# A change to a kernel

A Trainium2 kernel in raw Bass. Each change is traced through the code before it is run; then its result is given, and at the end why.

## The inputs

From the reference program:

~~~python
kernel_name = 'mk_perceiver_d1_seqx_r8_8704a6'
~~~

The reference program's inputs, by name, type and shape:

~~~text
x: float32 [1, 64, 256]
ctx_2048: float32 [1, 6272, 256]
L0_xattn_Wq: float32 [256, 256]
L0_xattn_Wk: float32 [256, 256]
L0_xattn_Wv: float32 [256, 256]
L0_attn_wq_codes: float32 [256, 2048]
L0_attn_wq_scales: float32 [8, 2048]
L0_attn_bq: float32 [2048]
L0_attn_wk_codes: float32 [256, 2048]
L0_attn_wk_scales: float32 [8, 2048]
L0_attn_bk: float32 [2048]
L0_attn_wv_codes: float32 [256, 2048]
L0_attn_wv_scales: float32 [8, 2048]
L0_attn_bv: float32 [2048]
L0_attn_wo_codes: float32 [2048, 256]
L0_attn_wo_scales: float32 [64, 256]
L0_attn_bo: float32 [256]
L0_ffn_gate_w: float32 [8, 256]
L0_ffn_gate_bias: float32 [8]
L0_ffn_shared_gw: float32 [704, 256]
L0_ffn_shared_dw: float32 [256, 352]
L0_ffn_up_w: float32 [8, 352, 256]
L0_ffn_down_w: float32 [8, 256, 176]
~~~

## The kernel

This version passes the check below. Parts that the changes do not touch are left out, as marked.

~~~python
from contextlib import ExitStack
import concourse.bass as bass
from concourse import mybir
F32 = mybir.dt.float32
F32R = mybir.dt.float32r
F16 = mybir.dt.float16
U32 = mybir.dt.uint32
ACT = mybir.ActivationFunctionType
ALU = mybir.AluOpType
AX_X = mybir.AxisListType.X
P = 128
N = 64
D = 256
DC = D // P
M = 6272
T = M // P
XH, XD = 32, 8
PAIRS = XH // 2
TERMS = 3
ROWS = TERMS * XD
RT = P // 2
PR = 2 * ROWS
KC = PAIRS * RT // P
VW = 2 * XD + 1
CT = 32
CG = P // CT
HALF = N * XH // 2
SH, SD = 16, 128
HJ = SH // 2
HB = HJ // 2
FEAT = SH * SD
QB = 32
WS = 1024
RING = 2
NSL = DC * FEAT // WS
NB = D // QB
NQKV = 3 * NSL
UNITS = 4 * NSL
E, TOPK, H, HS = 8, 2, 176, 352
HC = H // 2
NR = E // 2 + 1
U = 8
PROJ, KV, TR, PV = 5, 4, 3, -1
FIRST, LAST = -(PROJ + 1), T - PV
HEAD = KV
LOOP0 = 1 - PV
ITERS = (T - PROJ - 1 - LOOP0) // U
LOOP1 = LOOP0 + ITERS * U
LAG = 7
DEQ0, DEQ = 3, 3
LN_EPS, RMS_EPS = 1e-5, 1e-6
class Tile:
    def __init__(self, i, c):
        self.i, self.c = i, c
    def ahead(self, k):
        return Tile(self.i, self.c + k)
    def exists(self):
        return self.i is not None or 0 <= self.c < T
    def slot(self, n):
        return self.c % n
    def count(self, per=1, plus=0):
        at = per * self.c + plus
        if self.i is None:
            return at if at > 0 else None
        return self.i * (U * per) + at
    def landed(self):
        n = (self.c // 4 + 1) * 16
        return n if self.i is None else self.i * (16 * U // 4) + n
def steps(engine, body, after):
    for c in range(FIRST, LOOP0):
        body(Tile(None, c))
        if c in after:
            after[c]()
    with engine.Fori(0, ITERS) as i:
        for j in range(U):
            body(Tile(i, LOOP0 + j))
    for c in range(LOOP1, LAST + 1):
        body(Tile(None, c))
def wait(engine, semaphore, count):
    if count is not None:
        engine.wait_ge(semaphore, count)
def perceiver(nc, x, ctx_t, xwq, xwkv, codes, scales, wo_scales, qkv_bias, bo, gate_w, gate_bias,
              up_w, down_w, eye, expert_ids, pair_heads, out):
    with ExitStack() as stack:
        def sb(name, shape, dt=F32):
            return stack.enter_context(nc.sbuf_tensor(name, shape, dt))
        def sem(name):
            return stack.enter_context(nc.semaphore(name))
        once = {}
        def ready(name):
            if name not in once:
                once[name] = sem(name)
            return once[name]
# ... lines 94 to 97 left out
        eps_rms = sb("eps_rms", [P, 1])
# ... lines 99 to 101 left out
        wkv_hi = sb("wkv_hi", [P, DC, 2 * D], F32R)
        wkv_lo = sb("wkv_lo", [P, DC, 2 * D], F32R)
        w_all = sb("w_all", [P, 4 * NSL, WS])
        s_ring = sb("s_ring", [P, RING, WS])
        bias_t = sb("bias_t", [SD, 3, SH])
        bo_sb = sb("bo_sb", [N, D])
        gate_sb = sb("gate_sb", [P, DC, E])
        gb_sb = sb("gb_sb", [P, E])
        up_sb = sb("up_sb", [P, DC, NR, 2, 2 * H])
        dn_sb = sb("dn_sb", [HC, NR, 2, 2, D])
        ctx_f = sb("ctx_f", [P, 4, DC, P])
        ctx_hi = sb("ctx_hi", [P, 2, DC, P], F32R)
        ctx_lo = sb("ctx_lo", [P, 2, DC, P], F32R)
        k_sq = sb("k_sq", [P, 2, D])
        k_ss = sb("k_ss", [P, 2, XH])
        k_ln = sb("k_ln", [P, 2, XH])
        k_r = sb("k_r", [P, 2, XH])
        k_n = sb("k_n", [P, 2, D])
        k12 = sb("k12", [P, 4, PAIRS, RT], F16)
        v_flat = sb("v_flat", [P, 8 * PAIRS * VW])
        v_sb = v_flat[:].rearrange("p (s r v) -> p s r v", s=8, r=PAIRS)
        kT = sb("kT", [P, 4, KC, P], F16)
        q_blk = sb("q_blk", [P, KC, 2, N], F16)
        blk_mask = sb("blk_mask", [P, 2])
        zeros = sb("zeros", [P, 512], F16)
        room = sb("room", [P, 4 * HALF])
        probs = room[:, 0:4 * HALF].rearrange("p (s h n) -> p s h n", s=2, h=2)
# ... lines 129 to 162 left out
        g_sum = sb("g_sum", [P, 2])
        g_we = sb("g_we", [P, E // 2])
        sig, act_g, hid = (room[:, k * NR * H:(k + 1) * NR * H].rearrange("p (r n) -> p r n", n=H) for k in range(3))
        heT = room[0:HC, 3 * NR * H:3 * NR * H + 2 * NR * P].rearrange("p (r s m) -> p r s m", r=NR, s=2)
        ps = stack.enter_context(nc.psum_tensor("ps", [P, 8, 512], F32))
        ps_scores = [ps[:, 0:2, :], ps[:, 2:4, :]]
        ps_kv = [ps[:, 4, :], ps[:, 5, :]]
        ps_o = ps[:, 6, :]
        ps_oT = ps[0:N, 0:2, :].rearrange("p s (r v) -> p s r v", v=CT)
        ps_qk = [[ps[:, 0, :], ps[:, 2, :]], [ps[:, 1, :], ps[:, 3, :]]]
        ps_qkT = [[ps[:, 6, :], ps[:, 0, :]], [ps[:, 7, :], ps[:, 1, :]]]
        ps_v = [ps[:, 4, :], ps[:, 5, :]]
        ps_s = [ps[:, 2 + s, 0:2 * P] for s in range(2)]
        ps_pT = [ps[:, 6 + s, 0:2 * P] for s in range(2)]
        ps_oTh = [[ps[:, 2 * s + b, 0:HB * N].rearrange("p (j n) -> p j n", n=N) for b in range(2)] for s in range(2)]
        ps_wo, ps_down = ps[:, 7, 0:D], ps[:, 6, 0:D]
        ctx_in = [sem(f"ctx_in{k}") for k in range(4)]
        ctx_hi_done, ctx_lo_done = sem("ctx_hi_done"), sem("ctx_lo_done")
        kv_mm, sq_done, ss_done = sem("kv_mm"), sem("sq_done"), sem("ss_done")
        ln_done, r_done, kn_done = sem("ln_done"), sem("r_done"), sem("kn_done")
        k1_done, k2_done, v_done = sem("k1_done"), sem("k2_done"), sem("v_done")
        keys_in = [sem(f"keys_in{k}") for k in range(4)]
        scores_mm, exp_done, pv_done = sem("scores_mm"), sem("exp_done"), sem("pv_done")
        codes_in = [sem(f"codes_in{k}") for k in range(RING)]
        scales_in = [sem(f"scales_in{k}") for k in range(RING)]
# ... lines 188 to 196 left out
        def key_parts(tile):
            return k12[:, tile.slot(4), :, 0:PR].rearrange("p r (h a d) -> p r h a d", h=2, a=TERMS)
        def key_part(tile, a):
            return key_parts(tile)[:, :, :, a, :]
        block = stack.enter_context(nc.Block())
        @block.sync
        def _(sp):
            sp.dma_start(x_sb[:], x).then_inc(ready("x_in"), 16)
            sp.dma_start(wkv_f[:, 1], xwkv[:, 1]).then_inc(ready("wkv_in1"), 16)
            def load(t):
                if t >= 4:
                    sp.wait_ge(ctx_hi_done, t - 3)
                    sp.wait_ge(ctx_lo_done, t - 3)
                sp.dma_start(ctx_f[:, t % 4], ctx_t[t]).then_inc(ctx_in[t % 4], 16)
            def turn(t):
                sp.wait_ge(k2_done, t + 1)
                if t >= 4:
                    sp.wait_ge(scores_mm, 2 * t - 6)
                rows = k12[:, t % 4].rearrange("p r w -> p (r w)")
                sp.dma_start_transpose(kT[:, t % 4], rows).then_inc(keys_in[t % 4], 16)
            def load_codes(u):
                sp.dma_start(w_all[:, u], codes[:, u]).then_inc(codes_in[u % RING], 16)
            def load_scales(u):
                sp.wait_ge(ring_free[u % RING], u // RING + 1)
                if u < NQKV:
                    sp.dma_start(s_ring[:, u % RING, 0:512], scales[u].unsqueeze(0).to_broadcast(
                        [P // NB, NB, 512])).then_inc(scales_in[u % RING], 16)
                else:
                    sp.dma_start(s_ring[:, u % RING], wo_scales[u - NQKV].unsqueeze(0).to_broadcast(
                        [QB, P // QB, WS])).then_inc(scales_in[u % RING], 16)
            def load_round(r):
                sp.dma_start(up_sb[:, :, r], up_w[:, :, r]).then_inc(ready("up_in"), 16)
                sp.dma_start(dn_sb[:, r], down_w[:, r]).then_inc(ready("down_in"), 16)
            small = ((bias_t[:], qkv_bias), (bo_sb[:], bo.to_broadcast([N, D])), (gate_sb[:], gate_w),
                     (gb_sb[:], gate_bias.to_broadcast([P, E])), (iota[:], expert_ids))
            sp.dma_start(wq_sb[:], xwq).then_inc(ready("wq_in"), 16)
            load(1)
            sp.dma_start(blk_mask[:], pair_heads).then_inc(ready("mask_in"), 16)
            for t in range(2, T + LAG):
                if t >= LAG:
# ... lines 237 to 243 left out
                    load_scales(u)
                if 2 <= t < 2 + len(small):
                    dst, src = small[t - 2]
                    sp.dma_start(dst, src).then_inc(ready("small_in"), 16)
            for r in range(NR):
                load_round(r)
            sp.wait_ge(ready("y"), 1)
            sp.dma_start(out, x_sb[:]).then_inc(ready("out_written"), 16)
            sp.wait_ge(ready("out_written"), 16)
        @block.gpsimd
        def _(pool):
            pool.memset(zeros[:], 0.0).then_inc(ready("zeros"), 1)
            pool.memset(q_room[:, :, PR:RT], 0.0).then_inc(ready("pads"), 1)
            pool.memset(k12[:, :, :, PR:RT], 0.0).then_inc(ready("pads"), 1)
            pool.memset(v_sb[:, :, :, VW - 1], 1.0).then_inc(ready("v_ones"), 1)
            for k in range(RING):
                pool.memset(s_ring[0:1, k, 0:1], 0.0).then_inc(ring_free[k], 1)
            pool.wait_ge(ready("eye_in"), 16)
            nc.gpsimd.tensor_copy(ident16[:], ident[:]).then_inc(ready("ident16"), 1)
            def dequantise(u):
                pool.wait_ge(codes_in[u % RING], (u // RING + 1) * 16)
                pool.wait_ge(scales_in[u % RING], (u // RING + 1) * 16)
                if u < NQKV:
                    w = w_all[:, u].rearrange("p (c n) -> p c n", c=DC)
                    s = s_ring[:, u % RING, 0:512].unsqueeze(1).to_broadcast([P, DC, 512])
                else:
                    w, s = w_all[:, u], s_ring[:, u % RING]
                nc.gpsimd.tensor_tensor(w, w, s, ALU.mult).then_inc(ring_free[u % RING], 1)
            for c in range(FIRST, LAST + 1):
                t = Tile(None, c)
                split, keys = t.ahead(PROJ + 1), t.ahead(TR)
                if split.exists():
                    wait(pool, ctx_hi_done, split.count(plus=1))
                    nc.gpsimd.tensor_tensor(ctx_lo[:, split.slot(2)], ctx_f[:, split.slot(4)],
                                            ctx_hi[:, split.slot(2)].bitcast(F32),
                                            ALU.subtract).then_inc(ctx_lo_done, 1)
                if keys.exists():
                    wait(pool, k1_done, keys.count(plus=1))
                    nc.gpsimd.tensor_tensor(
                        key_part(keys, 2),
                        k_n[:, keys.slot(2)].rearrange("p (r h d) -> p r h d", h=2, d=XD),
                        key_part(keys, 0), ALU.subtract).then_inc(k2_done, 1)
                u, piece = divmod(c - DEQ0, DEQ)
                if 0 <= u < UNITS and piece == 0:
                    dequantise(u)
        def layernorm_act(act, name):
            act.wait_ge(ready(name + "_stats"), 2)
            nc.scalar.activation(rs[:, 0:1], mv[:, 1:2], ACT.Ln, bias=eps_ln[0:N]).then_inc(ready(name + "_ln"), 1)
            act.wait_ge(ready(name + "_ln"), 1)
            nc.scalar.activation(rs[:, 1:2], rs[:, 0:1], ACT.Exp, scale=-0.5).then_inc(ready(name + "_r"), 1)
        @block.scalar
        def _(act):
            nc.scalar.preload_act_table_set("natural_log_exp_and_others")
            act.dma_start(wkv_f[:, 0], xwkv[:, 0]).then_inc(ready("wkv_in0"), 16)
            act.dma_start(ident[:], eye).then_inc(ready("eye_in"), 16)
            act.dma_start(ctx_f[:, 0], ctx_t[0]).then_inc(ctx_in[0], 16)
            act.wait_ge(ready("eps_set"), 2)
            layernorm_act(act, "ln1")
            def rounded_weights(c):
                act.wait_ge(ready(f"wkv_in{c}"), 16)
                nc.scalar.activation(wkv_hi[:, c], wkv_f[:, c], ACT.Copy).then_inc(ready(f"wkv_hi{c}"), 1)
            rounded_weights(0)
            act.wait_ge(ctx_in[0], 16)
            nc.scalar.activation(ctx_hi[:, 0], ctx_f[:, 0], ACT.Copy).then_inc(ctx_hi_done, 1)
            rounded_weights(1)
            def queries_copied():
                act.wait_ge(ready("q_mm"), 1)
                nc.scalar.activation(q_f[:], ps[0:N, 0, 0:D], ACT.Copy).then_inc(ready("q_copied"), 1)
                act.wait_ge(ready("q_copied"), 1)
                nc.scalar.activation(q_sq[:], q_f[:], ACT.Square).then_inc(ready("q_sq"), 1)
            def queries_rms():
                act.wait_ge(ready("q_ss"), 1)
                nc.scalar.activation(q_ss[:, 1], q_ss[:, 0], ACT.Ln, bias=eps_rms[0:N],
                                     scale=1.0 / XD).then_inc(ready("q_ln"), 1)
                act.wait_ge(ready("q_ln"), 1)
                nc.scalar.activation(q_ss[:, 2], q_ss[:, 1], ACT.Exp, scale=-0.5).then_inc(ready("q_r"), 1)
            def exps(t, half):
                wait(act, scores_mm, t.count(2, half + 1))
                wait(act, pv_done, t.count(2, half - 3))
                nc.scalar.activation(probs[:, t.slot(2), half], ps_scores[half].rearrange("p b n -> p (b n)"),
                                     ACT.Exp).then_inc(exp_done, 1)
            def step(t):
                if t.exists():
                    exps(t, 0)
                r = t.ahead(KV)
                if r.exists():
                    a = r.slot(2)
                    wait(act, kv_mm, r.count(plus=1))
                    wait(act, ss_done, r.count(plus=-1))
                    nc.scalar.activation(k_sq[:, a], ps_kv[a][:, 0:D], ACT.Square).then_inc(sq_done, 1)
                if r.i is None and 0 <= r.c < HEAD:
                    nc.scalar.activation(v_sb[:, r.slot(8), :, 0:2 * XD], ps_kv[r.slot(2)][:, D:2 * D].rearrange("p (r v) -> p r v", v=2 * XD),
                                         ACT.Copy).then_inc(v_done, 1)
                if t.exists():
                    exps(t, 1)
                if r.exists():
                    wait(act, ss_done, r.count(plus=1))
                    nc.scalar.activation(k_ln[:, a], k_ss[:, a], ACT.Ln, bias=eps_rms[:],
                                         scale=1.0 / XD).then_inc(ln_done, 1)
                    wait(act, ln_done, r.count(plus=1))
                    wait(act, kn_done, r.count(plus=-1))
                    nc.scalar.activation(k_r[:, a], k_ln[:, a], ACT.Exp, scale=-0.5).then_inc(r_done, 1)
            steps(act, step, {-4: queries_copied, -3: queries_rms})
            layernorm_act(act, "ln2")
            for s in range(2):
                act.wait_ge(qk_mm, 2 * s + 1)
                nc.scalar.activation(qk_sb[:, 0, s], ps_qk[0][s], ACT.Copy).then_inc(q_out, 1)
                act.wait_ge(qk_mm, 2 * s + 2)
                nc.scalar.activation(qk_sb[:, 1, s], ps_qk[1][s], ACT.Copy).then_inc(k_out, 1)
            for s in range(2):
                pairs = slice(2 * s, 2 * s + 2)
                act.wait_ge(att_shifted, s + 1)
                nc.scalar.activation(s_p[:, pairs], s_p[:, pairs], ACT.Exp, scale=float(SD) ** -0.5).then_inc(att_exp, 1)
                act.wait_ge(v_mm, s + 1)
                nc.scalar.activation(v_tok[:, s * 512:(s + 1) * 512], ps_v[s], ACT.Copy).then_inc(v_out, 1)
                act.wait_ge(pT_mm, s + 1)
                nc.scalar.activation(pT[:, pairs], ps_pT[s].rearrange("p (i m) -> p i m", m=P),
                                     ACT.Copy).then_inc(pT_out, 1)
            layernorm_act(act, "ln3")
            act.wait_ge(ready("gate_mm"), 1)
            nc.scalar.activation(g_sc[:], ps[:, 6, 0:E], ACT.Sigmoid).then_inc(ready("gate_scores"), 1)
            def hidden_out(r):
                act.wait_ge(hT_mm, r + 1)
                nc.scalar.activation(heT[:, r], ps[0:HC, r, 0:2 * P].rearrange("p (s m) -> p s m", s=2),
                                     ACT.Copy).then_inc(hT_out, 1)
            for r in range(NR):
                act.wait_ge(up_mm, r + 1)
                nc.scalar.activation(sig[:, r], ps[:, r, 0:H], ACT.Sigmoid).then_inc(sig_done, 1)
                if r >= 2:
                    hidden_out(r - 2)
# ... lines 374 to 396 left out
        def _(dve):
# ... lines 398 to 401 left out
            for c in range(DC):
                dve.wait_ge(ready(f"wkv_hi{c}"), 1)
                nc.vector.tensor_tensor(wkv_lo[:, c], wkv_f[:, c], wkv_hi[:, c].bitcast(F32), ALU.subtract).then_inc(
                    ready(f"wkv_lo{c}"), 1)
            dve.wait_ge(ready("ln1_hT_mm"), 1)
            nc.vector.tensor_copy(hT[:], ps[:, 5, 0:DC * N].rearrange("p (c n) -> p c n", c=DC)).then_inc(
                ready("ln1_hT"), 1)
            qn = q_n[:].rearrange("p (h d) -> p h d", d=XD)
            qp = q_n[:].rearrange("p (r h d) -> p r h d", h=2, d=XD)
            def queries_squared():
                dve.wait_ge(ready("q_sq"), 1)
                nc.vector.tensor_reduce(q_ss[:, 0], q_sq[:].rearrange("p (h d) -> p h d", d=XD), AX_X,
                                        ALU.add).then_inc(ready("q_ss"), 1)
            def queries_split():
                dve.wait_ge(ready("q_r"), 1)
                nc.vector.scalar_tensor_tensor(
                    qn, q_f[:].rearrange("p (h d) -> p h d", d=XD), float(XD) ** -0.5,
                    q_ss[:, 2].unsqueeze(2).to_broadcast([N, XH, XD]), ALU.mult, ALU.mult).then_inc(
                    ready("q_n"), 1)
                dve.wait_ge(ready("q_n"), 1)
                for a in (0, 2):
                    nc.vector.tensor_copy(q_parts[:, :, :, a, :], qp).then_inc(ready("q_parts"), 1)
                dve.wait_ge(ready("q_parts"), 2)
                nc.vector.tensor_tensor(q_parts[:, :, :, 1, :], qp, q_parts[:, :, :, 0, :],
                                        ALU.subtract).then_inc(ready("q_parts"), 1)
            def queries_placed():
                dve.wait_ge(ready("qT_mm"), 1)
                dve.wait_ge(ready("mask_in"), 16)
                q_t = ps[:, 1, :].bitcast(F16)[:, 0:KC * N].rearrange("p (c n) -> p c n", c=KC)
                for s in range(2):
                    nc.vector.tensor_scalar(q_blk[:, :, s], q_t, blk_mask[:, s:s + 1], None,
                                            ALU.mult).then_inc(ready("q_blk"), 1)
            def split_context(t):
                split = t.ahead(PROJ + 1)
                if split.i is None and split.c == 0:
                    return
                if split.exists():
                    a = split.slot(4)
                    n = (split.c // 4 + 1) * 16
                    dve.wait_ge(ctx_in[a], n if split.i is None else split.i * (16 * U // 4) + n)
                    if split.i is None and split.c == 1:
                        dve.wait_ge(ctx_hi_done, 1)
                    wait(dve, kv_mm, split.count(plus=-1))
                    nc.vector.tensor_copy(ctx_hi[:, split.slot(2)], ctx_f[:, a]).then_inc(ctx_hi_done, 1)
            def keys_summed(r):
                wait(dve, sq_done, r.count(plus=1))
                wait(dve, ln_done, r.count(plus=-1))
                nc.vector.tensor_reduce(k_ss[:, r.slot(2)], k_sq[:, r.slot(2)].rearrange(
                    "p (h d) -> p h d", d=XD), AX_X, ALU.add).then_inc(ss_done, 1)
            def values_copied(r):
                wait(dve, kv_mm, r.count(plus=1))
                wait(dve, pv_done, r.count(2, -10))
                if r.i is None and r.c == HEAD:
                    dve.wait_ge(v_done, HEAD)
                nc.vector.tensor_copy(
                    v_sb[:, r.slot(8), :, 0:2 * XD],
                    ps_kv[r.slot(2)][:, D:2 * D].rearrange("p (r v) -> p r v", v=2 * XD)).then_inc(v_done, 1)
            def keys_scaled(r):
                kn = k_n[:, r.slot(2)].rearrange("p (h d) -> p h d", d=XD)
                wait(dve, r_done, r.count(plus=1))
                wait(dve, k2_done, r.count(plus=-1))
                nc.vector.tensor_tensor(
                    kn, ps_kv[r.slot(2)][:, 0:D].rearrange("p (h d) -> p h d", d=XD),
                    k_r[:, r.slot(2)].unsqueeze(2).to_broadcast([P, XH, XD]), ALU.mult).then_inc(kn_done, 1)
                wait(dve, kn_done, r.count(plus=1))
                back = r.ahead(-4)
                if back.exists():
                    dve.wait_ge(keys_in[back.slot(4)], back.landed())
                pairs = k_n[:, r.slot(2)].rearrange("p (r h d) -> p r h d", h=2, d=XD)
                nc.vector.tensor_copy(key_parts(r)[:, :, :, 0:2, :], pairs.unsqueeze(3).to_broadcast(
                    [P, PAIRS, 2, 2, XD])).then_inc(k1_done, 1)
            def step(t):
                r = t.ahead(KV)
                if r.i is None and r.c < HEAD:
                    if r.exists():
                        keys_summed(r)
                    split_context(t)
                    if r.exists():
                        keys_scaled(r)
                else:
                    split_context(t)
                    if r.exists():
                        keys_summed(r)
                        values_copied(r)
                        keys_scaled(r)
            steps(dve, step, {-4: queries_squared, -3: queries_split, -2: queries_placed})
            dve.wait_ge(pv_done, 2 * T)
            nc.vector.tensor_copy(o_sb[:], ps_o).then_inc(ready("o_sb"), 1)
            dve.wait_ge(ready("oT_cross"), 1)
            nc.vector.reciprocal(o_den[:], ps_oT[:, :, :, VW - 1]).then_inc(ready("o_den"), 1)
            dve.wait_ge(ready("o_den"), 1)
            for h in range(2):
                nc.vector.tensor_tensor(
                    o_cat[:, :, h, :], ps_oT[:, h, :, h * XD:(h + 1) * XD],
                    o_den[:, h].unsqueeze(2).to_broadcast([N, PAIRS, XD]), ALU.mult).then_inc(ready("o_cat"), 1)
            dve.wait_ge(ready("o_cat"), 2)
            nc.vector.tensor_tensor(x1[:], x_sb[:], o_cat[:].rearrange("p r h d -> p (r h d)"), ALU.add).then_inc(
# ... lines 499 to 503 left out
            dve.wait_ge(ready("ln2_hT_mm"), 1)
            nc.vector.tensor_copy(hT[:], ps[:, 5, 0:DC * N].rearrange("p (c n) -> p c n", c=DC)).then_inc(
                ready("ln2_hT"), 1)
            def turned(w, s, turned_mm):
                dve.wait_ge(turned_mm, s + 1)
                heads = slice(s * HB, (s + 1) * HB)
                nc.vector.tensor_tensor(
                    qkT[:, w, heads], ps_qkT[w][s].rearrange("p (j b n) -> p j b n", j=HB, b=2),
                    bias_t[:, w].rearrange("p (b j) -> p j b", b=2)[:, heads].unsqueeze(3).to_broadcast([SD, HB, 2, N]),
                    ALU.add).then_inc(biased, 1)
            def shifted(s):
                sc = ps_s[s].rearrange("p (i b k) -> p i b k", i=2, b=2)
                pairs = slice(2 * s, 2 * s + 2)
                dve.wait_ge(att_mm, s + 1)
                nc.vector.tensor_reduce(s_max[:, pairs], sc, AX_X, ALU.max).then_inc(att_max, 1)
                dve.wait_ge(att_max, s + 1)
                nc.vector.tensor_tensor(s_p[:, pairs], sc, s_max[:, pairs].unsqueeze(3).to_broadcast([P, 2, 2, N]),
                                        ALU.subtract).then_inc(att_shifted, 1)
            def normalised(s):
                pairs = slice(2 * s, 2 * s + 2)
                dve.wait_ge(att_exp, s + 1)
                nc.vector.tensor_reduce(s_sum[:, pairs], s_p[:, pairs], AX_X, ALU.add).then_inc(att_sum, 1)
                dve.wait_ge(att_sum, s + 1)
                nc.vector.reciprocal(s_inv[:, pairs], s_sum[:, pairs]).then_inc(att_inv, 1)
                dve.wait_ge(att_inv, s + 1)
                nc.vector.tensor_tensor(s_p[:, pairs], s_p[:, pairs], s_inv[:, pairs].unsqueeze(3).to_broadcast(
                    [P, 2, 2, N]), ALU.mult).then_inc(att_p, 1)
            def values_out(s):
                heads = slice(s * HB, (s + 1) * HB)
                dve.wait_ge(oT_mm, s + 1)
                for b in range(2):
                    nc.vector.tensor_tensor(
                        oT[:, b, heads], ps_oTh[s][b],
                        bias_t[:, 2, b * HJ + s * HB:b * HJ + (s + 1) * HB].unsqueeze(2).to_broadcast([SD, HB, N]),
                        ALU.add).then_inc(oT_out, 1)
# ... lines 539 to 560 left out
            def link(i):
                route[0] += 1
                i.then_inc(r, 1)
                dve.wait_ge(r, route[0])
# ... lines 565 to 593 left out
        def _(pe):
            def transpose_h(name):
                pe.wait_ge(ready(name + "_h"), 1)
                for c in range(DC):
                    last = nc.tensor.transpose(ps[:, 5, c * N:(c + 1) * N], h_sb[:, c * P:(c + 1) * P],
                                               ident[0:N, 0:N])
                last.then_inc(ready(name + "_hT_mm"), 1)
            def keep_busy(n):
                for _ in range(n):
                    nc.tensor.matmul(ps[:, 3, :], zeros[:, 0:P], zeros[:], start=True, stop=True, skip_group_check=True)
            def contract(dst, rhs, **flags):
                for c in range(DC):
                    last = nc.tensor.matmul(dst, hT[:, c, :], rhs(c), start=(c == 0), stop=(c == DC - 1))
                return last
# ... lines 608 to 612 left out
            def queries_mm():
                pe.wait_ge(ready("wq_in"), 16)
                pe.wait_ge(ready("ln1_hT"), 1)
                contract(ps[0:N, 0, 0:D], lambda c: wq_sb[:, c, :]).then_inc(ready("q_mm"), 1)
            def queries_turned():
# ... lines 618 to 624 left out
                last.then_inc(ready("qT_mm"), 1)
            def scores(t, half):
                if half == 0:
                    if t.i is None and t.c == 0:
                        pe.wait_ge(ready("q_blk"), 2)
                        pe.wait_ge(ready("v_ones"), 1)
                    pe.wait_ge(keys_in[t.slot(4)], t.landed())
                wait(pe, exp_done, t.count(2, half - 1))
                for k in range(PAIRS // 2):
                    r = half * PAIRS // 2 + k
                    e, at = k % 2, k // 2 * P
                    rows = slice(e * RT, e * RT + PR)
                    last = nc.tensor.matmul(ps_scores[half][:, e, at:at + P], kT[rows, t.slot(4), r // 2],
                                            q_blk[rows, r // 2].rearrange("p h n -> p (h n)"), start=(k < 2),
                                            stop=(k >= PAIRS // 2 - 2), skip_group_check=True)
                last.then_inc(scores_mm, 1)
            def values(t, half):
                wait(pe, exp_done, t.count(2, half + 1))
                if half == 0:
                    wait(pe, v_done, t.count(plus=1))
                for k in range(PAIRS // 2):
                    r = half * PAIRS // 2 + k
                    j, g = r % CG, r // CG
                    at = k % 2 * 512 + k // 2 * P
                    last = nc.tensor.matmul(ps_o[CT * j:CT * j + VW, g * P:(g + 1) * P], v_sb[:, t.slot(8), r],
                                            probs[:, t.slot(2), half, at:at + P], start=False,
                                            stop=False, skip_group_check=True)
                last.then_inc(pv_done, 1)
            def step(t):
                pv, kv = t.ahead(PV), t.ahead(PROJ)
                for half in range(2):
                    if t.exists():
                        scores(t, half)
                for half in range(2):
                    if pv.exists():
                        values(pv, half)
                if kv.exists():
                    wait(pe, ctx_hi_done, kv.count(plus=1))
                    wait(pe, v_done, kv.count(plus=-1))
                    wait(pe, kn_done, kv.count(plus=-1))
                    a = kv.slot(2)
                    for c in range(DC):
                        if kv.i is None and kv.c == 0:
                            pe.wait_ge(ready(f"wkv_hi{c}"), 1)
                        nc.tensor.matmul(ps_kv[a], ctx_hi[:, a, c], wkv_hi[:, c], start=(c == 0), stop=False)
                        if kv.i is None and kv.c == 0:
                            pe.wait_ge(ready(f"wkv_lo{c}"), 1)
                        nc.tensor.matmul(ps_kv[a], ctx_hi[:, a, c], wkv_lo[:, c], start=False, stop=False)
                    wait(pe, ctx_lo_done, kv.count(plus=1))
                    for c in range(DC):
                        last = nc.tensor.matmul(ps_kv[a], ctx_lo[:, a, c], wkv_hi[:, c], start=False, stop=(c == DC - 1))
                    last.then_inc(kv_mm, 1)
            steps(pe, step, {-5: queries_mm, -2: queries_turned})
            pe.wait_ge(ready("o_sb"), 1)
            for h in range(2):
                for g in range(CG):
                    at = g * P + h * N
                    last = nc.tensor.transpose(ps[0:N, h, g * P:(g + 1) * P], o_sb[:, at:at + N], ident[:])
            last.then_inc(ready("oT_cross"), 1)
# ... lines 684 to 688 left out
            def project(dst, w, s):
                for c in range(DC):
                    for b in range(2):
                        last = nc.tensor.matmul(dst[b * N:(b + 1) * N], hT[:, c, :],
                                                w_all[:, 3 * (2 * b + s) + w, c * 512:(c + 1) * 512],
                                                start=(c == 0), stop=(c == DC - 1), skip_group_check=True)
                return last
            def turn_heads(w, s, copied, done):
                pe.wait_ge(copied, s + 1)
                for j in range(HB):
                    last = nc.tensor.transpose(ps_qkT[w][s][:, j * P:(j + 1) * P],
                                               qk_sb[:, w, s, j * SD:(j + 1) * SD], ident[:])
                last.then_inc(done, 1)
# ... lines 702 to 710 left out
            def turn_probs(s):
                pe.wait_ge(att_p, s + 1)
                for i in range(2):
                    last = nc.tensor.transpose(ps_pT[s][:, i * P:(i + 1) * P],
                                               s_p[:, 2 * s + i].rearrange("p b k -> p (b k)"), ident[:])
                last.then_inc(pT_mm, 1)
# ... lines 717 to 727 left out
            def join_heads(s):
                pe.wait_ge(oT_out, 2 * s + 2)
                for j in range(s * HB, (s + 1) * HB):
                    for b in range(2):
                        last = nc.tensor.matmul(ps_wo[b * N:(b + 1) * N], oT[:, b, j], wo[:, b * HJ + j],
                                                start=(j == 0), stop=(j == HJ - 1), skip_group_check=True)
                return last
# ... lines 735 to 763 left out
            def go_up(r):
                for c in range(DC):
                    for a in range(2):
                        last = nc.tensor.matmul(ps[a * N:(a + 1) * N, r, 0:2 * H], hT[:, c, :], up_sb[:, c, r, a],
                                                start=(c == 0), stop=(c == DC - 1), skip_group_check=True)
                last.then_inc(up_mm, 1)
            def turn_hidden(r):
                pe.wait_ge(hid_done, r + 1)
                for s in range(2):
                    last = nc.tensor.transpose(ps[0:HC, r, s * P:(s + 1) * P], hid[:, r, s * HC:(s + 1) * HC], ident[:])
                last.then_inc(hT_mm, 1)
            def go_down(r):
                pe.wait_ge(hT_out, r + 1)
                for s in range(2):
                    for a in range(2):
                        last = nc.tensor.matmul(ps_down[a * N:(a + 1) * N], heT[:, r, s, a * N:(a + 1) * N],
                                                dn_sb[:, r, a, s], start=(r == 0 and s == 0),
                                                stop=(r == NR - 1 and s == 1), skip_group_check=True)
                return last
# ... lines 783 to 795 left out
def kernel(x, ctx_2048, L0_xattn_Wq, L0_xattn_Wk, L0_xattn_Wv, L0_attn_wq_codes, L0_attn_wq_scales,
# ... lines 797 to 803 left out
    def rows(w):
        w = np.asarray(w)
        return w.reshape(NB, DC, P // NB, w.shape[1]).transpose(2, 0, 1, 3).reshape(P, DC, w.shape[1])
    wkv = np.concatenate([np.asarray(L0_xattn_Wk), np.asarray(L0_xattn_Wv)])
    wkv = wkv.reshape(XH, XD, 2, D).transpose(2, 0, 1, 3).reshape(2 * D, D)
    def v_cols(w):
        w = np.asarray(w)
        return w.reshape(-1, SH, P // QB, QB).transpose(0, 1, 3, 2).reshape(w.shape)
# ... lines 812 to 826 left out
    arrays = {
# ... lines 828 to 843 left out
        "expert_ids": np.tile(np.arange(E, dtype=np.float32), (P, 1)),
# ... lines 845 to 848 left out
    args = [nc.dram_tensor(n, a.shape, mybir.dt.from_np(a.dtype), kind="ExternalInput").ap()
            for n, a in arrays.items()]
    out = nc.dram_tensor("out", (N, D), F32, kind="ExternalOutput").ap()
# ... lines 852 to 855 left out
~~~

## The check

Each version is built for the chip and then run in the instruction-level simulator with its race detector on. The run must end, and the outputs must be finite and agree with the reference within bounds. A version can fail by a data race, a semaphore race, a deadlock, NaN or inf, wrong values, a read of memory that it has not written, or a refusal by the build. The simulator fills memory that was never written with NaN and refuses most reads of bytes that still belong to an earlier tile.

## Change 1, to the kernel above

~~~diff
--- before.py
+++ after.py
@@ -39,15 +39,16 @@
 E, TOPK, H, HS = 8, 2, 176, 352
 HC = H // 2
 NR = E // 2 + 1
-U = 8
-PROJ, KV, TR, PV = 5, 4, 3, -1
-FIRST, LAST = -(PROJ + 1), T - PV
-HEAD = KV
-LOOP0 = 1 - PV
-ITERS = (T - PROJ - 1 - LOOP0) // U
+U = 12
+SPLIT, PROJ, KV, TR = 9, 7, 6, 4
+FIRST, LAST = -SPLIT, T
+HEAD = 6
+LOOP0 = 4
+ITERS = (T - SPLIT - LOOP0) // U
 LOOP1 = LOOP0 + ITERS * U
-LAG = 7
-DEQ0, DEQ = 3, 3
+LAG = 9
+DEQ0, DEQ = 2, 3
+BANKS, VALUES = 3, 12
 LN_EPS, RMS_EPS = 1e-5, 1e-6
 class Tile:
     def __init__(self, i, c):
@@ -58,6 +59,17 @@
         return self.i is not None or 0 <= self.c < T
     def slot(self, n):
         return self.c % n
+    def is_odd(self):
+        return self.c % 2 == 1
+    def is_first(self, n):
+        return self.i is None and self.c < n
+    def batch(self, plus=0):
+        if self.i is None and self.c < 2:
+            return self.c + 1 + plus if self.c + 1 + plus > 0 else None
+        at = self.c // 2 + 2 + plus
+        if self.i is None:
+            return at if at > 0 else None
+        return self.i * (U // 2) + at
     def count(self, per=1, plus=0):
         at = per * self.c + plus
         if self.i is None:
@@ -108,18 +120,18 @@
         gate_sb = sb("gate_sb", [P, DC, E])
         gb_sb = sb("gb_sb", [P, E])
         up_sb = sb("up_sb", [P, DC, NR, 2, 2 * H])
-        dn_sb = sb("dn_sb", [HC, NR, 2, 2, D])
         ctx_f = sb("ctx_f", [P, 4, DC, P])
-        ctx_hi = sb("ctx_hi", [P, 2, DC, P], F32R)
-        ctx_lo = sb("ctx_lo", [P, 2, DC, P], F32R)
+        ctx_hi = sb("ctx_hi", [P, 4, DC, P], F32R)
+        ctx_lo = sb("ctx_lo", [P, 4, DC, P], F32R)
         k_sq = sb("k_sq", [P, 2, D])
-        k_ss = sb("k_ss", [P, 2, XH])
-        k_ln = sb("k_ln", [P, 2, XH])
-        k_r = sb("k_r", [P, 2, XH])
-        k_n = sb("k_n", [P, 2, D])
+        k_ss = sb("k_ss", [P, 2, 2, XH])
+        k_ln = sb("k_ln", [P, 2, 2, XH])
+        k_r = sb("k_r", [P, 2, 2, XH])
+        k_n = sb("k_n", [P, 4, D])
         k12 = sb("k12", [P, 4, PAIRS, RT], F16)
-        v_flat = sb("v_flat", [P, 8 * PAIRS * VW])
-        v_sb = v_flat[:].rearrange("p (s r v) -> p s r v", s=8, r=PAIRS)
+        late = sb("late", [P, NR * 4 * D])
+        dn_sb = late[0:HC, :].rearrange("p (r a s d) -> p r a s d", r=NR, a=2, s=2)
+        v_sb = late[:, 0:VALUES * PAIRS * VW].rearrange("p (s r v) -> p s r v", s=VALUES, r=PAIRS)
         kT = sb("kT", [P, 4, KC, P], F16)
         q_blk = sb("q_blk", [P, KC, 2, N], F16)
         blk_mask = sb("blk_mask", [P, 2])
@@ -166,7 +178,7 @@
         heT = room[0:HC, 3 * NR * H:3 * NR * H + 2 * NR * P].rearrange("p (r s m) -> p r s m", r=NR, s=2)
         ps = stack.enter_context(nc.psum_tensor("ps", [P, 8, 512], F32))
         ps_scores = [ps[:, 0:2, :], ps[:, 2:4, :]]
-        ps_kv = [ps[:, 4, :], ps[:, 5, :]]
+        ps_kv = [ps[:, 4, :], ps[:, 5, :], ps[:, 7, :]]
         ps_o = ps[:, 6, :]
         ps_oT = ps[0:N, 0:2, :].rearrange("p s (r v) -> p s r v", v=CT)
         ps_qk = [[ps[:, 0, :], ps[:, 2, :]], [ps[:, 1, :], ps[:, 3, :]]]
@@ -226,6 +238,7 @@
                         [QB, P // QB, WS])).then_inc(scales_in[u % RING], 16)
             def load_round(r):
                 sp.dma_start(up_sb[:, :, r], up_w[:, :, r]).then_inc(ready("up_in"), 16)
+            def load_down(r):
                 sp.dma_start(dn_sb[:, r], down_w[:, r]).then_inc(ready("down_in"), 16)
             small = ((bias_t[:], qkv_bias), (bo_sb[:], bo.to_broadcast([N, D])), (gate_sb[:], gate_w),
                      (gb_sb[:], gate_bias.to_broadcast([P, E])), (iota[:], expert_ids))
@@ -247,6 +260,9 @@
                     sp.dma_start(dst, src).then_inc(ready("small_in"), 16)
             for r in range(NR):
                 load_round(r)
+            sp.wait_ge(pv_done, 2 * T)
+            for r in range(NR):
+                load_down(r)
             sp.wait_ge(ready("y"), 1)
             sp.dma_start(out, x_sb[:]).then_inc(ready("out_written"), 16)
             sp.wait_ge(ready("out_written"), 16)
@@ -271,17 +287,17 @@
                 nc.gpsimd.tensor_tensor(w, w, s, ALU.mult).then_inc(ring_free[u % RING], 1)
             for c in range(FIRST, LAST + 1):
                 t = Tile(None, c)
-                split, keys = t.ahead(PROJ + 1), t.ahead(TR)
+                split, keys = t.ahead(SPLIT), t.ahead(TR)
                 if split.exists():
                     wait(pool, ctx_hi_done, split.count(plus=1))
-                    nc.gpsimd.tensor_tensor(ctx_lo[:, split.slot(2)], ctx_f[:, split.slot(4)],
-                                            ctx_hi[:, split.slot(2)].bitcast(F32),
+                    nc.gpsimd.tensor_tensor(ctx_lo[:, split.slot(4)], ctx_f[:, split.slot(4)],
+                                            ctx_hi[:, split.slot(4)].bitcast(F32),
                                             ALU.subtract).then_inc(ctx_lo_done, 1)
                 if keys.exists():
                     wait(pool, k1_done, keys.count(plus=1))
                     nc.gpsimd.tensor_tensor(
                         key_part(keys, 2),
-                        k_n[:, keys.slot(2)].rearrange("p (r h d) -> p r h d", h=2, d=XD),
+                        k_n[:, keys.slot(4)].rearrange("p (r h d) -> p r h d", h=2, d=XD),
                         key_part(keys, 0), ALU.subtract).then_inc(k2_done, 1)
                 u, piece = divmod(c - DEQ0, DEQ)
                 if 0 <= u < UNITS and piece == 0:
@@ -322,28 +338,43 @@
                 wait(act, pv_done, t.count(2, half - 3))
                 nc.scalar.activation(probs[:, t.slot(2), half], ps_scores[half].rearrange("p b n -> p (b n)"),
                                      ACT.Exp).then_inc(exp_done, 1)
+            def squares(r):
+                wait(act, kv_mm, r.count(plus=1))
+                wait(act, ss_done, r.count(plus=-1))
+                nc.scalar.activation(k_sq[:, r.slot(2)], ps_kv[r.slot(BANKS)][:, 0:D], ACT.Square).then_inc(sq_done, 1)
+            def values_first(r):
+                nc.scalar.activation(
+                    v_sb[:, r.slot(VALUES), :, 0:2 * XD],
+                    ps_kv[r.slot(BANKS)][:, D:2 * D].rearrange("p (r v) -> p r v", v=2 * XD),
+                    ACT.Copy).then_inc(v_done, 1)
+            def keys_rms(r, first, last):
+                a = r.slot(4) // 2
+                wait(act, ss_done, r.count(plus=1))
+                nc.scalar.activation(k_ln[:, a, first:last + 1], k_ss[:, a, first:last + 1], ACT.Ln, bias=eps_rms[:],
+                                     scale=1.0 / XD).then_inc(ln_done, 1)
+                wait(act, ln_done, r.batch())
+                wait(act, kn_done, r.count(plus=-3 - last))
+                nc.scalar.activation(k_r[:, a, first:last + 1], k_ln[:, a, first:last + 1], ACT.Exp,
+                                     scale=-0.5).then_inc(r_done, 1)
             def step(t):
+                r = t.ahead(KV)
                 if t.exists():
                     exps(t, 0)
-                r = t.ahead(KV)
-                if r.exists():
-                    a = r.slot(2)
-                    wait(act, kv_mm, r.count(plus=1))
-                    wait(act, ss_done, r.count(plus=-1))
-                    nc.scalar.activation(k_sq[:, a], ps_kv[a][:, 0:D], ACT.Square).then_inc(sq_done, 1)
-                if r.i is None and 0 <= r.c < HEAD:
-                    nc.scalar.activation(v_sb[:, r.slot(8), :, 0:2 * XD], ps_kv[r.slot(2)][:, D:2 * D].rearrange("p (r v) -> p r v", v=2 * XD),
-                                         ACT.Copy).then_inc(v_done, 1)
-                if t.exists():
+                if t.exists() and not t.is_odd():
                     exps(t, 1)
                 if r.exists():
-                    wait(act, ss_done, r.count(plus=1))
-                    nc.scalar.activation(k_ln[:, a], k_ss[:, a], ACT.Ln, bias=eps_rms[:],
-                                         scale=1.0 / XD).then_inc(ln_done, 1)
-                    wait(act, ln_done, r.count(plus=1))
-                    wait(act, kn_done, r.count(plus=-1))
-                    nc.scalar.activation(k_r[:, a], k_ln[:, a], ACT.Exp, scale=-0.5).then_inc(r_done, 1)
-            steps(act, step, {-4: queries_copied, -3: queries_rms})
+                    squares(r)
+                    if r.is_first(HEAD):
+                        values_first(r)
+                if t.exists() and t.is_odd():
+                    exps(t, 1)
+                if r.exists() and r.is_first(2):
+                    keys_rms(r, r.c, r.c)
+                elif r.exists() and r.is_odd():
+                    keys_rms(r, 0, 1)
+                elif r.i is None and r.c == T - 1:
+                    keys_rms(r, 0, 0)
+            steps(act, step, {-6: queries_copied, -5: queries_rms})
             layernorm_act(act, "ln2")
             for s in range(2):
                 act.wait_ge(qk_mm, 2 * s + 1)
@@ -432,59 +463,63 @@
                     nc.vector.tensor_scalar(q_blk[:, :, s], q_t, blk_mask[:, s:s + 1], None,
                                             ALU.mult).then_inc(ready("q_blk"), 1)
             def split_context(t):
-                split = t.ahead(PROJ + 1)
+                split = t.ahead(SPLIT)
                 if split.i is None and split.c == 0:
                     return
                 if split.exists():
                     a = split.slot(4)
-                    n = (split.c // 4 + 1) * 16
-                    dve.wait_ge(ctx_in[a], n if split.i is None else split.i * (16 * U // 4) + n)
+                    dve.wait_ge(ctx_in[a], split.landed())
                     if split.i is None and split.c == 1:
                         dve.wait_ge(ctx_hi_done, 1)
-                    wait(dve, kv_mm, split.count(plus=-1))
-                    nc.vector.tensor_copy(ctx_hi[:, split.slot(2)], ctx_f[:, a]).then_inc(ctx_hi_done, 1)
+                    wait(dve, kv_mm, split.count(plus=-3))
+                    nc.vector.tensor_copy(ctx_hi[:, a], ctx_f[:, a]).then_inc(ctx_hi_done, 1)
             def keys_summed(r):
                 wait(dve, sq_done, r.count(plus=1))
-                wait(dve, ln_done, r.count(plus=-1))
-                nc.vector.tensor_reduce(k_ss[:, r.slot(2)], k_sq[:, r.slot(2)].rearrange(
+                wait(dve, ln_done, r.batch(-2))
+                nc.vector.tensor_reduce(k_ss[:, r.slot(4) // 2, r.slot(2)], k_sq[:, r.slot(2)].rearrange(
                     "p (h d) -> p h d", d=XD), AX_X, ALU.add).then_inc(ss_done, 1)
             def values_copied(r):
                 wait(dve, kv_mm, r.count(plus=1))
-                wait(dve, pv_done, r.count(2, -10))
+                wait(dve, pv_done, r.count(2, 2 - 2 * VALUES))
                 if r.i is None and r.c == HEAD:
                     dve.wait_ge(v_done, HEAD)
                 nc.vector.tensor_copy(
-                    v_sb[:, r.slot(8), :, 0:2 * XD],
-                    ps_kv[r.slot(2)][:, D:2 * D].rearrange("p (r v) -> p r v", v=2 * XD)).then_inc(v_done, 1)
+                    v_sb[:, r.slot(VALUES), :, 0:2 * XD],
+                    ps_kv[r.slot(BANKS)][:, D:2 * D].rearrange("p (r v) -> p r v", v=2 * XD)).then_inc(v_done, 1)
             def keys_scaled(r):
-                kn = k_n[:, r.slot(2)].rearrange("p (h d) -> p h d", d=XD)
-                wait(dve, r_done, r.count(plus=1))
-                wait(dve, k2_done, r.count(plus=-1))
+                kn = k_n[:, r.slot(4)].rearrange("p (h d) -> p h d", d=XD)
+                wait(dve, r_done, r.batch())
+                wait(dve, k2_done, r.count(plus=-3))
                 nc.vector.tensor_tensor(
-                    kn, ps_kv[r.slot(2)][:, 0:D].rearrange("p (h d) -> p h d", d=XD),
-                    k_r[:, r.slot(2)].unsqueeze(2).to_broadcast([P, XH, XD]), ALU.mult).then_inc(kn_done, 1)
+                    kn, ps_kv[r.slot(BANKS)][:, 0:D].rearrange("p (h d) -> p h d", d=XD),
+                    k_r[:, r.slot(4) // 2, r.slot(2)].unsqueeze(2).to_broadcast([P, XH, XD]),
+                    ALU.mult).then_inc(kn_done, 1)
+            def keys_rounded(r):
                 wait(dve, kn_done, r.count(plus=1))
                 back = r.ahead(-4)
                 if back.exists():
                     dve.wait_ge(keys_in[back.slot(4)], back.landed())
-                pairs = k_n[:, r.slot(2)].rearrange("p (r h d) -> p r h d", h=2, d=XD)
+                pairs = k_n[:, r.slot(4)].rearrange("p (r h d) -> p r h d", h=2, d=XD)
                 nc.vector.tensor_copy(key_parts(r)[:, :, :, 0:2, :], pairs.unsqueeze(3).to_broadcast(
                     [P, PAIRS, 2, 2, XD])).then_inc(k1_done, 1)
             def step(t):
                 r = t.ahead(KV)
-                if r.i is None and r.c < HEAD:
-                    if r.exists():
-                        keys_summed(r)
+                if r.exists() and r.is_first(HEAD):
+                    keys_summed(r)
                     split_context(t)
-                    if r.exists():
-                        keys_scaled(r)
                 else:
                     split_context(t)
                     if r.exists():
                         keys_summed(r)
                         values_copied(r)
-                        keys_scaled(r)
-            steps(dve, step, {-4: queries_squared, -3: queries_split, -2: queries_placed})
+                if r.exists() and (r.is_first(2) or (r.i is None and r.c == T - 1)):
+                    keys_scaled(r)
+                    keys_rounded(r)
+                elif r.exists() and r.is_odd():
+                    for k in (r.ahead(-1), r):
+                        keys_scaled(k)
+                        keys_rounded(k)
+            steps(dve, step, {-6: queries_squared, -5: queries_split, -4: queries_placed})
             dve.wait_ge(pv_done, 2 * T)
             nc.vector.tensor_copy(o_sb[:], ps_o).then_inc(ready("o_sb"), 1)
             dve.wait_ge(ready("oT_cross"), 1)
@@ -646,35 +681,59 @@
                     r = half * PAIRS // 2 + k
                     j, g = r % CG, r // CG
                     at = k % 2 * 512 + k // 2 * P
-                    last = nc.tensor.matmul(ps_o[CT * j:CT * j + VW, g * P:(g + 1) * P], v_sb[:, t.slot(8), r],
+                    last = nc.tensor.matmul(ps_o[CT * j:CT * j + VW, g * P:(g + 1) * P], v_sb[:, t.slot(VALUES), r],
                                             probs[:, t.slot(2), half, at:at + P], start=False,
                                             stop=False, skip_group_check=True)
                 last.then_inc(pv_done, 1)
+            def project_first(j):
+                for c in range(DC):
+                    pe.wait_ge(ctx_hi_done, 1)
+                    pe.wait_ge(ready(f"wkv_hi{c}"), 1)
+                    nc.tensor.matmul(ps_kv[0], ctx_hi[:, 0, c], wkv_hi[:, c], start=(c == 0), stop=False)
+                    pe.wait_ge(ready(f"wkv_lo{c}"), 1)
+                    nc.tensor.matmul(ps_kv[0], ctx_hi[:, 0, c], wkv_lo[:, c], start=False, stop=False)
+                pe.wait_ge(ctx_lo_done, 1)
+                for c in range(DC):
+                    last = nc.tensor.matmul(ps_kv[0], ctx_lo[:, 0, c], wkv_hi[:, c], start=False, stop=(c == DC - 1))
+                last.then_inc(kv_mm, 1)
+            top, low = slice(0, P // 2), slice(P // 2, P)
+            def project_halves(j):
+                upper, lower = j, j.ahead(-1)
+                if lower.i is None and lower.c == 0:
+                    lower = Tile(None, -1)
+                if upper.exists():
+                    wait(pe, ctx_hi_done, upper.count(plus=1))
+                    wait(pe, ctx_lo_done, upper.count(plus=1))
+                    wait(pe, v_done, upper.count(plus=1 - BANKS))
+                    wait(pe, kn_done, upper.count(plus=1 - BANKS))
+                terms = [(x, w, c) for x, w in ((ctx_hi, wkv_hi), (ctx_hi, wkv_lo), (ctx_lo, wkv_hi)) for c in range(DC)]
+                for k, (x, w, c) in enumerate(terms):
+                    if upper.exists():
+                        nc.tensor.matmul(ps_kv[upper.slot(BANKS)], x[top, upper.slot(4), c], w[top, c],
+                                         start=(k == 0), stop=False, skip_group_check=True)
+                    if lower.exists():
+                        last = nc.tensor.matmul(ps_kv[lower.slot(BANKS)], x[low, lower.slot(4), c], w[low, c],
+                                                start=False, stop=(k == len(terms) - 1), skip_group_check=True)
+                if lower.exists():
+                    last.then_inc(kv_mm, 1)
             def step(t):
-                pv, kv = t.ahead(PV), t.ahead(PROJ)
-                for half in range(2):
+                j, before = t.ahead(PROJ), t.ahead(-1)
+                if t.exists():
+                    scores(t, 0)
+                if t.exists() and not t.is_odd():
+                    scores(t, 1)
+                if j.i is None and j.c == 0:
+                    project_first(j)
+                elif j.exists() or j.ahead(-1).exists():
+                    project_halves(j)
+                if t.is_odd():
                     if t.exists():
-                        scores(t, half)
-                for half in range(2):
-                    if pv.exists():
-                        values(pv, half)
-                if kv.exists():
-                    wait(pe, ctx_hi_done, kv.count(plus=1))
-                    wait(pe, v_done, kv.count(plus=-1))
-                    wait(pe, kn_done, kv.count(plus=-1))
-                    a = kv.slot(2)
-                    for c in range(DC):
-                        if kv.i is None and kv.c == 0:
-                            pe.wait_ge(ready(f"wkv_hi{c}"), 1)
-                        nc.tensor.matmul(ps_kv[a], ctx_hi[:, a, c], wkv_hi[:, c], start=(c == 0), stop=False)
-                        if kv.i is None and kv.c == 0:
-                            pe.wait_ge(ready(f"wkv_lo{c}"), 1)
-                        nc.tensor.matmul(ps_kv[a], ctx_hi[:, a, c], wkv_lo[:, c], start=False, stop=False)
-                    wait(pe, ctx_lo_done, kv.count(plus=1))
-                    for c in range(DC):
-                        last = nc.tensor.matmul(ps_kv[a], ctx_lo[:, a, c], wkv_hi[:, c], start=False, stop=(c == DC - 1))
-                    last.then_inc(kv_mm, 1)
-            steps(pe, step, {-5: queries_mm, -2: queries_turned})
+                        scores(t, 1)
+                    for v in (before, t):
+                        for half in range(2):
+                            if v.exists():
+                                values(v, half)
+            steps(pe, step, {-7: queries_mm, -4: queries_turned})
             pe.wait_ge(ready("o_sb"), 1)
             for h in range(2):
                 for g in range(CG):
~~~

### Trace

**1. The diff, hunk by hunk.**
- Constants: `U = 12`, SPLIT/PROJ/KV/TR = 9/7/6/4, `HEAD = 6`, `LOOP0 = 4`, LAG, DEQ0, `BANKS, VALUES = 3, 12`.
- `Tile`: `is_odd`, `is_first` and `batch` are added.
- SBUF: ctx_hi, ctx_lo and k_n get four slots; k_ss, k_ln and k_r get two pairs; `late` holds v_sb and dn_sb.
- PSUM: `ps_kv` gains bank 7.
- sync: `load_down` runs behind `pv_done`.
- gpsimd: slot moduli and offsets.
- scalar: Ln/Exp by pairs, and a new order of exps.
- vector: scaling by pairs, and `keys_rounded` split off.
- tensor: projection in row halves across steps, values by pairs.

**2. Loop bounds.** T = 49, so FIRST = -9, LAST = 49 and ITERS = (49-9-4)//12 = 3, giving LOOP1 = 40. The largest looped c is 39, and its split is 48, which exists. 12 divides by 2, 3, 4 and 12, so every slot is the same on each trip. `landed` adds 48 per trip, which is 12/4 loads of 16.

**3. Batch numbers.** Tile 0 gives 1, tile 1 gives 2, tiles 2 and 3 give 3, tiles 46 and 47 give 25, tile 48 gives 26. Increments of `ln_done`: two singles, 23 pairs, one last, 26 in all. A trip adds 6 = U/2. `r.ahead(-1)` of an odd tile has the same number, so `wait(dve, r_done, r.batch())` fits both.

**4. k_ss and k_sq reuse.** Tile 4 overwrites tile 0's cell and waits `r.batch(-2)` = 2; tile 0 was batch 1. Tile 10 waits 7-2 = 5, the batch of tiles 6 and 7. k_sq still has two slots, and `squares` waits ss_done at r-1, covering tile r-2. Both are covered.

**5. Is k_r overwritten too early?** `wait(act, kn_done, r.count(plus=-3 - last))` for r = 7 gives 3, which covers tiles 0 to 2, while cells of tiles 2 and 3 are rewritten. Tile 3 would need 4. But this Exp also follows ss_done ≥ 8. The vector queue reaches `keys_summed(7)` only after `keys_rounded(3)`, whose `wait(dve, kn_done, r.count(plus=1))` demanded 4. That wait closes it through ss_done.

**6. Projection counts.** At c = -7, `project_first` fills bank 0 and kv_mm becomes 1. At c = -6, upper is 1 and lower is replaced by tile -1, so nothing increments. At c = -5, upper 2 goes to bank 2, lower 1 to bank 1, kv_mm = 2. At step c tile c+6 finishes, exactly `r`. At c = 42, j = 49 and only lower 48 runs, kv_mm = 49.

**7. Accumulation and row halves.** Upper starts its bank with `start=(k == 0)`; lower adds with `start=False` in the next step, with no other start on that bank between. In one step the two halves use banks j%3 and (j-1)%3. Could top and low rows meet in one bank? Between the last top write to bank (j-1)%3 and the first low write there stands the next top matmul, on the same row group. The Trainium skill's TensorE page says MATMULs start and end in program order, so the low write comes after. Partitions 0 to 63 and 64 to 127 are legal row starts.

**8. Bank reuse of ps_kv.** Upper tile u waits v_done and kn_done ≥ u-2, which covers tile u-3, the bank's former owner. The square's read precedes v_done: in the head ACT squares then copies, and later `keys_summed` waits sq_done before `values_copied`. That wait also keeps ACT's and DVE's reads of a bank apart, as the skill's PSUM page requires. Bank 5 held ln1's transpose; `queries_mm` after step -7 waits `ln1_hT`, before tile 1 is written at -6. In the printed loop nothing else uses bank 7.

**9. Context slots.** Split s waits kv_mm ≥ s-3, covering tile s-4 in both halves. gpsimd's ctx_lo write follows ctx_hi_done for the same tile, so it inherits this. k_n's four slots are held by `k2_done` at r-3, tile r-4.

**10. Deadlock in the head.** ACT at -6 needs kv_mm 1 (PE at -7) and ss_done 1 (DVE at -6). `queries_copied` needs q_mm, issued after -7. PE at -5 needs split 2, done at -7. `queries_split` after -5 needs q_r, which ACT makes after -5. PE at -4 needs kn_done 1, made at -6. The chain runs forward.

**11. Deadlock in the steady state.** At odd c, PE does scores half 0, projection, scores half 1, then values c-1 and c. ACT does exp half 0, squares (kv_mm from this projection), exp half 1. Exps of even t need values of t-2, issued at t-1; exps of odd t need t-2, issued at t-2. PE's kn_done for tile c+4 is made by DVE at step c-2 or c-1. `keys_rounded` needs the turn of r-4, whose keys gpsimd finished earlier. The last odd step is c = 49, where `before` = 48 runs, so pv_done reaches 98.

**12. Values ring.** Tile r waits pv_done ≥ 2r-22, covering tile r-12. The loop begins with r.c = 10, so the looped expression is i*24-2 on the first trip and 0 for the next tile. A negative target should be met at once under signed comparison; the Trainium skill does not say how it compares. Later trips give 22 and 46, correct.

**13. `late`.** v_sb takes 3264 of 5120 words. `v_ones` is set by gpsimd and PE waits for it. `load_down` waits `pv_done, 2 * T`, after every values matmul and thus after every v_sb write. Space shrinks: 4096+768+2048-8704 = -1792 bytes.

**14. Omitted lines.** The sync lines that place turns, loads and scales against LAG and DEQ, and parts of `queries_turned` and `attend`, are left out. For the printed part, dequantise u runs at c = 2+3u, ending at 47 for u = 15, within LAST.

**15. Weighing.** No race or wrong count was found. The riskiest new access is the row-half accumulation into the rotating ps_kv banks, closed by v_done and kn_done at `1 - BANKS` with in-order matmuls. What remains is the negative target of step 12 and the unseen sync schedule. The forecast is a pass.

Verdict before the run: it passes the check (chance of passing: 76 in 100).

### Result

The version failed with a data race.

~~~text
PsumBankConflict: PSUM bank conflict (core 0): PE WRITE(ps) and the earlier PE WRITE(ps) both use PSUM bank 5, partitions 0-31, and nothing orders them: the earlier instruction is PE instruction #26 and engine PE is only synchronized with PE instructions through #12. PSUM collision: two Tensor Engine matmuls from different row tiles (stationary operands at SBUF partitions 0 and 64, tiling mode 64x128) write the same PSUM bank quadrant (partitions 0-127 and 0-127) without ordering. The PE array runs different row tiles of one tiling mode concurrently; on trn2 this is NRT error 1004 (PSUM_COLLISION) at 4 or more fp32 columns per matmul and silently wrong sums at 1-2 columns.
Prior Instruction I-1781 :  PE Matmult out=[dt.float32@ps_set+2560:[[4096, 128], [1, 512]]] in=[dt.float32r@wkv_hi_set+512:[[1024, 64], [1, 512]], dt.float32r@ctx_lo_set+384:[[1024, 64], [1, 128]]] start_tensor_calc=False stop_tensor_calc=False tile_size=(64, 128) tile_position=(0, 0) 
Current Instruction I-1785 :  PE Matmult out=[dt.float32@ps_set+2560:[[4096, 128], [1, 512]]] in=[dt.float32r@wkv_hi_set+65536:[[1024, 64], [1, 512]], dt.float32r@ctx_hi_set+65792:[[1024, 64], [1, 128]]] start_tensor_calc=False stop_tensor_calc=False tile_size=(64, 128) tile_position=(64, 0) 
~~~

## Trying a fix

The message names two TensorE writes to bank 5 (offset 2560 = 5*512) from stationary rows 0 and 64. The earlier one, I-1781, reads `ctx_lo` at 384: slot 1, c = 1, the last `top` matmul of tile 1. The current one, I-1785, reads `ctx_hi` at 65792 = 64*1024 + 256: the first `low` matmul of tile 1, one step later. `project_halves`, which splits a tile over two row tiles, sets this off. Step 7 of the trace relied on program order, which does not separate different row tiles. The repair must let each `low` half wait until its tile's last `top` matmul has completed; a count on that matmul does this and keeps the halves. `project_first` uses all rows, and the row tiles in `scores` write separate banks.

~~~diff
--- before.py
+++ after.py
@@ -707,9 +707,13 @@
                     wait(pe, v_done, upper.count(plus=1 - BANKS))
                     wait(pe, kn_done, upper.count(plus=1 - BANKS))
+                if lower.exists():
+                    wait(pe, ready("upper_mm"), lower.count())
                 terms = [(x, w, c) for x, w in ((ctx_hi, wkv_hi), (ctx_hi, wkv_lo), (ctx_lo, wkv_hi)) for c in range(DC)]
                 for k, (x, w, c) in enumerate(terms):
                     if upper.exists():
-                        nc.tensor.matmul(ps_kv[upper.slot(BANKS)], x[top, upper.slot(4), c], w[top, c],
-                                         start=(k == 0), stop=False, skip_group_check=True)
+                        first = nc.tensor.matmul(ps_kv[upper.slot(BANKS)], x[top, upper.slot(4), c], w[top, c],
+                                                 start=(k == 0), stop=False, skip_group_check=True)
+                        if k == len(terms) - 1:
+                            first.then_inc(ready("upper_mm"), 1)
                     if lower.exists():
                         last = nc.tensor.matmul(ps_kv[lower.slot(BANKS)], x[low, lower.slot(4), c], w[low, c],
~~~

Tiles 1 to 48 each raise `upper_mm` once, so tile n's lower half waits for n; at c = 42 it waits for 48. A trip adds 12, as `count` expects. The increment is always issued one step earlier, so no cycle arises. Bank reuse remains guarded by `kn_done` and `v_done`. The cost is one semaphore. The remaining risks are the looped target -2 of `values_copied` and the unseen sync lines; a pass is likelier. Chance of passing: 82 in 100.

The patched version stopped with an error in the simulator.

~~~text
ValueError: sem-ge-reg wait on semaphore #121 (pv_done) compares with register DVE_tmp_1325 = -2, which the hardware reads as unsigned 4294967294. A wait value must be between 0 and 2147483647.
~~~

### A second try, on top of the first

The first fault no longer shows: the run got past the bank 5 report to one that it had hidden. Now the wait on `pv_done` compares with -2, read as unsigned 4294967294. In `values_copied`, `r.count(2, 2 - 2 * VALUES)` is 2r - 22. The loop starts at c = 4, so its first r is 10, and the register holds i*24 - 2: -2 on the first trip. `count` drops non-positive targets only outside the loop. Step 12 of the trace saw the value and wrongly took it as met. The target must never be negative in the loop: `4 - 2 * VALUES` gives i*24 there, and covers one more tile than slot reuse needs. The other printed looped counts are positive on the first trip, the least being 5 in `exps`.

~~~diff
--- before.py
+++ after.py
@@ -481,5 +481,5 @@
             def values_copied(r):
                 wait(dve, kv_mm, r.count(plus=1))
-                wait(dve, pv_done, r.count(2, 2 - 2 * VALUES))
+                wait(dve, pv_done, r.count(2, 4 - 2 * VALUES))
                 if r.i is None and r.c == HEAD:
                     dve.wait_ge(v_done, HEAD)
~~~

The looped targets start at 0 for r = 10 and 2 for r = 11, both in range. Tile r now waits for the values of tile r - 11, stricter than the r - 12 that shares its slot, so reuse stays safe. At step c that is tile c - 5, which PE issues by step c - 4, so no cycle arises. What remains is the unprinted sync schedule and any later fault still hidden; a pass is likelier. Chance of passing: 86 in 100.

The patched version passed the check.

Together the two patches pass, with no bank conflict left and no wait value out of range; the patched version was not run on a chip. Both faults are cured: a completion wait orders the halves, and the looped target starts at 0. Slot reuse needs only tile r - 12, so waiting for r - 11 is one tile stricter than the ring needs. "wrongly took it as met" overstates step 12, which assumed "signed comparison"; step 15 left it open.

## Why change 1 failed

The rule that decides the first fault stands in the message and on the PSUM page: different row tiles may not access one bank at the same time, and software must synchronise them. The earlier kernel projected with all 128 rows, one row tile.

The second rule is the second message's: a wait value held in a register is read as unsigned and must lie between 0 and 2147483647. Before the change the loop began at c = 2 with KV = 4, so `r.count(2, -10)` started at 2.

On a chip the skill page reports error 1004 or wrong sums for such overlap, so harm is likely. Whether this pair, with one top matmul between, overlaps was not run.

The trace in hindsight. Step 7 asked the right question, "Could top and low rows meet in one bank?", and closed it wrongly with "so the low write comes after." Ordered starts and ends do not exclude overlap: the TensorE page has different row tiles running concurrently, about 4 ns apart, and the drain of one matmul overlapping the fill of the next. The intervening top matmul writes another bank and signals nothing. Tile 48 does not even have one: at c = 42 only its lower half runs in `project_halves`, so that sentence of step 7 is false for the last tile.

The printed code showed it: `top` and `low` start at partitions 0 and 64, both write the same `ps_kv` slot, and `kv_mm` is incremented only after the last low term.

Step 8 checked the bank's former owners and its readers, not the two halves of one tile against each other, and step 15 repeated the error with "in-order matmuls".

Step 12 computed the target of -2 correctly but leaned on signed comparison; step 15 named it as a remaining risk, yet the forecast stayed a pass. The counts in steps 2, 3, 6 and 13 recount correctly.

To carry over. When matmuls from different row tiles of one tiling mode write the same quadrant of one PSUM bank, look for a wait, direct or through another engine, or an explicit drain, that puts the completion of the earlier one before the later one; TensorE program order does not replace it. In a loop, check that each wait target held in a register stays between 0 and 2147483647 on every trip; a target that rises with the trip is least on the first.
